# Run-time skipping of empty expert tiles in the mixture-of-experts phase, driven by per-expert token counts

A Trainium2 kernel in raw Bass for eight cores, reviewed for correctness before it was run.

## The reference

~~~python
import numpy as np
import jax
import jax.numpy as jnp
def _softmax(x, axis=-1):
    return jax.nn.softmax(x, axis=axis)
def _gelu(x):
    return jax.nn.gelu(x, approximate=True)
def _silu(x):
    return jax.nn.silu(x)
def _sigmoid(x):
    return jax.nn.sigmoid(x)
def _layernorm(x, axis=-1, eps=1e-5):
    m = jnp.mean(x, axis=axis, keepdims=True)
    v = jnp.var(x, axis=axis, keepdims=True)
    return (x - m) / jnp.sqrt(v + eps)
def _scatter_add(tgt, idx, src, axis=0):
    return tgt.at[idx].add(src)
def _segment_sum(src, seg, n):
    return jax.ops.segment_sum(src, seg, n)
kernel_name = 'mk_prb_d1_jaxref_1024_a22f3e'
def setup_inputs(seed: int = 0):
    np.random.seed(seed)
    _w = jnp.asarray
    def _L0_attn_setup():
        import jax, jax.numpy as jnp
        import numpy as np
        B, N, H = (4, 4096, 1024)
        NUM_HEADS = 16
        HEAD_DIM = H // NUM_HEADS
        EPS = 1e-05
        def _layernorm(x, g, b):
            mu = jnp.mean(x, axis=-1, keepdims=True)
            var = jnp.mean(jnp.square(x - mu), axis=-1, keepdims=True)
            return (x - mu) * jax.lax.rsqrt(var + EPS) * g + b
        key = jax.random.key(seed)
        ks = jax.random.split(key, 12)
        s = 0.02
        return {'x': jax.random.normal(ks[0], (B, N, H), dtype=jnp.float32), 'w_qkv': jax.random.normal(ks[1], (3 * H, H), dtype=jnp.float32) * s, 'b_qkv': jax.random.normal(ks[2], (3 * H,), dtype=jnp.float32) * s, 'w_g1': jax.random.normal(ks[3], (HEAD_DIM, H), dtype=jnp.float32) * s, 'b_g1': jax.random.normal(ks[4], (HEAD_DIM,), dtype=jnp.float32) * s, 'w_g2': jax.random.normal(ks[5], (H, HEAD_DIM), dtype=jnp.float32) * s, 'b_g2': jax.random.normal(ks[6], (H,), dtype=jnp.float32) * s, 'w_out': jax.random.normal(ks[7], (H, H), dtype=jnp.float32) * s, 'b_out': jax.random.normal(ks[8], (H,), dtype=jnp.float32) * s, 'ln_g': jnp.ones((H,), dtype=jnp.float32), 'ln_b': jnp.zeros((H,), dtype=jnp.float32)}
    _L0_attn_in = _L0_attn_setup()
    def _L0_ffn_setup():
        import jax, jax.numpy as jnp
        import numpy as np
        B, T, D, E, TOP_K = (4, 4096, 1024, 8, 2)
        CAPACITY_FACTOR = 1.5
        key = jax.random.key(seed)
        k1, k2, k3 = jax.random.split(key, 3)
        x = jax.random.normal(k1, (B, T, D), dtype=jnp.float32)
        Wr = jax.random.normal(k2, (E, D), dtype=jnp.float32) * 0.02
        We = jax.random.normal(k3, (E, D, D), dtype=jnp.float32) * 0.02
        return {'x': x, 'Wr': Wr, 'We': We}
    _L0_ffn_in = _L0_ffn_setup()
    _d = {
        "L0_attn_x": _L0_attn_in["x"],
        "L0_attn_w_qkv": _L0_attn_in["w_qkv"],
        "L0_attn_b_qkv": _L0_attn_in["b_qkv"],
        "L0_attn_w_g1": _L0_attn_in["w_g1"],
        "L0_attn_b_g1": _L0_attn_in["b_g1"],
        "L0_attn_w_g2": _L0_attn_in["w_g2"],
        "L0_attn_b_g2": _L0_attn_in["b_g2"],
        "L0_attn_w_out": _L0_attn_in["w_out"],
        "L0_attn_b_out": _L0_attn_in["b_out"],
        "L0_attn_ln_g": _L0_attn_in["ln_g"],
        "L0_attn_ln_b": _L0_attn_in["ln_b"],
        "L0_ffn_Wr": _L0_ffn_in["Wr"],
        "L0_ffn_We": _L0_ffn_in["We"],
    }
    _x0 = _d["L0_attn_x"]
    _d["L0_attn_x"] = jax.random.normal(jax.random.fold_in(jax.random.key(seed), 1), (8, 2048, 1024), dtype=_x0.dtype)
    del _x0
    return _d
def reference(L0_attn_x, L0_attn_w_qkv, L0_attn_b_qkv, L0_attn_w_g1, L0_attn_b_g1, L0_attn_w_g2, L0_attn_b_g2, L0_attn_w_out, L0_attn_b_out, L0_attn_ln_g, L0_attn_ln_b, L0_ffn_Wr, L0_ffn_We):
    def _L0_attn_ref(x, w_qkv, b_qkv, w_g1, b_g1, w_g2, b_g2, w_out, b_out, ln_g, ln_b):
        import jax, jax.numpy as jnp
        import numpy as np
        B, N, H = (4, 4096, 1024)
        NUM_HEADS = 16
        HEAD_DIM = H // NUM_HEADS
        EPS = 1e-05
        def _layernorm(x, g, b):
            mu = jnp.mean(x, axis=-1, keepdims=True)
            var = jnp.mean(jnp.square(x - mu), axis=-1, keepdims=True)
            return (x - mu) * jax.lax.rsqrt(var + EPS) * g + b
        b, n, hdim = x.shape
        qkv = jnp.einsum('bnh,oh->bno', x, w_qkv) + b_qkv
        q, k, v = jnp.split(qkv, 3, axis=-1)
        def split_heads(t):
            return t.reshape(b, n, NUM_HEADS, HEAD_DIM).transpose(0, 2, 1, 3)
        q, k, v = (split_heads(q), split_heads(k), split_heads(v))
        q = jax.nn.silu(q)
        k = jax.nn.softmax(k, axis=-2)
        if n <= HEAD_DIM:
            attn = jnp.einsum('bhnd,bhmd->bhnm', q, k)
            out = jnp.einsum('bhnm,bhmd->bhnd', attn, v)
        else:
            kv = jnp.einsum('bhnd,bhne->bhde', k, v)
            out = jnp.einsum('bhnd,bhde->bhne', q, kv)
        out = out.transpose(0, 2, 1, 3).reshape(b, n, hdim)
        out = _layernorm(out, ln_g, ln_b)
        gate_hidden = jnp.einsum('bnh,dh->bnd', x, w_g1) + b_g1
        gate = jax.nn.sigmoid(jnp.einsum('bnd,hd->bnh', gate_hidden, w_g2) + b_g2)
        out = out * gate
        out = jnp.einsum('bnh,oh->bno', out, w_out) + b_out
        return out
    def _L0_ffn_ref(x, Wr, We):
        import jax, jax.numpy as jnp
        import numpy as np
        B, T, D, E, TOP_K = (4, 4096, 1024, 8, 2)
        CAPACITY_FACTOR = 1.5
        Bb, Tt, Dd = x.shape
        Ee = Wr.shape[0]
        K = TOP_K
        C = int(Tt * K / Ee * CAPACITY_FACTOR) + 1
        logits = jnp.einsum('btd,ed->bte', x, Wr)
        top_vals, top_idx = jax.lax.top_k(logits, K)
        w = jax.nn.softmax(top_vals, axis=-1)
        flat_e = top_idx.reshape(Bb, Tt * K)
        oh = jax.nn.one_hot(flat_e, Ee, dtype=jnp.int32)
        pos_all = jnp.cumsum(oh, axis=1) - oh
        pos = jnp.take_along_axis(pos_all, flat_e[..., None], axis=-1)[..., 0]
        keep = pos < C
        b_idx = jnp.arange(Bb, dtype=jnp.int32)[:, None]
        dst = (b_idx * Ee + flat_e) * C + pos
        dst = jnp.where(keep, dst, Bb * Ee * C).reshape(-1)
        x_rep = jnp.repeat(x, K, axis=1).reshape(-1, Dd)
        buf = jnp.zeros((Bb * Ee * C, Dd), dtype=x.dtype).at[dst].add(x_rep, mode='drop')
        expert_in = buf.reshape(Bb, Ee, C, Dd)
        expert_out = jnp.einsum('becd,edf->becf', expert_in, We)
        gathered = jnp.take(expert_out.reshape(Bb * Ee * C, Dd), dst, axis=0, mode='fill', fill_value=0.0)
        gathered = gathered.reshape(Bb, Tt, K, Dd)
        out = jnp.einsum('btk,btkd->btd', w, gathered)
        return out
    x = L0_attn_x
    xn = _layernorm(x, axis=-1)
    x = x + _L0_attn_ref(xn, L0_attn_w_qkv, L0_attn_b_qkv, L0_attn_w_g1, L0_attn_b_g1, L0_attn_w_g2, L0_attn_b_g2, L0_attn_w_out, L0_attn_b_out, L0_attn_ln_g, L0_attn_ln_b) + _L0_ffn_ref(xn, L0_ffn_Wr, L0_ffn_We)
    return x
~~~

## The kernel before

This version passed the check below.

~~~python
import contextlib
import numpy as np
import concourse.bass as bass
import concourse.mybir as mybir
from concourse.bass_utils import run_bass_kernel_spmd
F32 = mybir.dt.float32
BF16 = mybir.dt.bfloat16
U32 = mybir.dt.uint32
I32 = mybir.dt.int32
AF = mybir.ActivationFunctionType
ALU = mybir.AluOpType
AX = mybir.AxisListType
T = 2048
D = 1024
HC = 8
NT = 16
NB = 4
E = 8
CAP = 769
ET = 7
SE = ET * 128
NSLOT = E * SE
NJE = E * ET
EPS = 1e-5
class Count:
    def __init__(self, sem):
        self.sem = sem
        self.n = 0
    def up(self, k):
        self.n += k
        return (self, self.n)
class Lane:
    def __init__(self, sem):
        self.count = Count(sem)
        self.steps = []
        self.passed = {}
    def after(self, *toks):
        for tok in toks:
            if tok is None:
                continue
            c, v = tok
            if self.passed.get(c, 0) < v:
                self.passed[c] = v
                self.steps.append((None, c, v))
    def run(self, make, *toks, sig=True):
        self.after(*toks)
        if not sig:
            self.steps.append((make, None, 0))
            return None
        self.steps.append((make, self.count, 1))
        return self.count.up(1)
    def move(self, slot, out, in_, *toks):
        self.after(*toks)
        self.steps.append((lambda eng: eng.dma_start(out=out, in_=in_), slot, 16))
        return slot.up(16)
    def play(self, eng):
        for make, c, v in self.steps:
            if make is None:
                eng.wait_ge(c.sem, v)
            elif c is None:
                make(eng)
            else:
                make(eng).then_inc(c.sem, v)
def build_nc():
    nc = bass.Bass("TRN2", target_bir_lowering=False)
    def din(n, s):
        return nc.dram_tensor(n, s, F32, kind="ExternalInput").ap()
    x_tm = din("x_tm", [T, D])
    wq_t = din("wq_t", [D, D])
    wk_t = din("wk_t", [D, D])
    wv_t = din("wv_t", [D, D])
    wo_t = din("wo_t", [D, D])
    wg1_t = din("wg1_t", [D, 64])
    wg2_t = din("wg2_t", [64, D])
    wr_t = din("wr_t", [D, E])
    we = din("we", [E, D, D])
    bq_d = din("bq_d", [128, HC])
    bk_d = din("bk_d", [128, HC])
    bg1_d = din("bg1_d", [64, 1])
    bg2_d = din("bg2_d", [128, HC])
    bv_d = din("bv_d", [128, D])
    bo_d = din("bo_d", [128, D])
    gam_d = din("gam", [128, HC])
    bet_d = din("bet", [128, HC])
    ltri_d = din("ltri", [128, 128])
    ident_d = din("ident", [128, 128])
    y = nc.dram_tensor("y", [T, D], F32, kind="ExternalOutput").ap()
    xn_d = nc.dram_tensor("xn_d", [T, D], BF16, kind="Internal").ap()
    tab_d = nc.dram_tensor("tab_d", [NSLOT + 128, 1], U32, kind="Internal").ap()
    eo_d = nc.dram_tensor("eo_d", [NSLOT + 128, D], BF16, kind="Internal").ap()
    with contextlib.ExitStack() as ctx:
        def sb(n, s, d):
            return ctx.enter_context(nc.sbuf_tensor(n, s, d))
        def counter(n):
            return Count(ctx.enter_context(nc.semaphore(n)))
        xnt = sb("xnt", [128, NT * D], BF16)
        vq = sb("vq", [128, NT * D], BF16)
        stage = sb("stage", [128, NT * D], BF16)
        wring = [sb(f"wr{i}", [128, HC * D], BF16) for i in range(3)]
        wlate = sb("wlate", [128, 2 * HC * D], BF16)
        wsl = [w[:] for w in wring] + [wlate[:, 0:HC * D], wlate[:, HC * D:2 * HC * D]]
        wv3 = [w.rearrange("p (c o) -> p c o", c=HC) for w in wsl]
        xnT = xnt[:].rearrange("p (c t) -> p c t", c=HC)
        zT = xnT
        v_sb = vq[:].rearrange("p (n d) -> p n d", n=NT)
        qT = vq[:].rearrange("p (c t) -> p c t", c=HC)
        def cut(region, at, n, d=BF16):
            k = 2 if d == F32 else 1
            a = region[:, at // 2: at // 2 + n * k]
            return a.bitcast(d) if d != BF16 else a
        KB = 1024
        xf = [cut(wlate, (16 + i * 4) * KB, D, F32) for i in range(4)]
        xhi = [cut(stage, i * 2 * KB, D) for i in range(4)]
        lo = [cut(stage, (8 + i * 2) * KB, D) for i in range(2)]
        xloT = [cut(stage, (12 + i * 2) * KB, D).rearrange("p (c k) -> p c k", c=HC)
                for i in range(2)]
        xnf = [cut(stage, (16 + i * 4) * KB, D, F32) for i in range(2)]
        xg = [cut(stage, i * 2 * KB, D) for i in range(4)]
        xgT = [cut(stage, (8 + i * 2) * KB, D).rearrange("p (c k) -> p c k", c=HC)
               for i in range(3)]
        eo = [cut(stage, (14 + i * 2) * KB, D) for i in range(3)]
        n_sb = [cut(stage, (20 + i * 2) * KB, D) for i in range(4)]
        gate = [cut(stage, (28 + i) * KB, 512) for i in range(2)]
        t1 = [cut(stage, (30 + i) * KB, 512) for i in range(2)]
        xb = [cut(vq, i * 4 * KB, D, F32) for i in range(5)]
        g0 = [cut(vq, (20 + i * 2) * KB, D) for i in range(2)]
        g1 = [cut(vq, (24 + i * 2) * KB, D) for i in range(2)]
        bo_sb = cut(vq, 28 * KB, D, F32)
        bv_sb = sb("bv_sb", [128, D], F32)
        gh = sb("gh", [64, T], BF16)
        wg1_sb = sb("wg1_sb", [128, HC, 64], BF16)
        wg2_sb = sb("wg2_sb", [64, D], BF16)
        wr_f = sb("wr_f", [128, HC, E], F32)
        wr_hl = sb("wr_hl", [128, HC, 2 * E], BF16)
        ident = sb("ident_sb", [128, 128], BF16)
        ltri = sb("ltri_sb", [128, 128], BF16)
        ones = sb("ones", [128, 128], BF16)
        bq_sb = sb("bq_sb", [128, HC], F32)
        bk_sb = sb("bk_sb", [128, HC], F32)
        bg1_sb = sb("bg1_sb", [64, 1], F32)
        bg2_sb = sb("bg2_sb", [128, HC], F32)
        gam_sb = sb("gam_sb", [128, HC], F32)
        bet_sb = sb("bet_sb", [128, HC], F32)
        eps_sb = sb("eps_sb", [128, 1], F32)
        half_sb = sb("half_sb", [128, 1], F32)
        bst = sb("bst", [128, 2, 2, 6], F32)
        mv = sb("mv", [128, 2, 2], F32)
        sd = sb("sd", [128, 2], F32)
        rs = sb("rs", [128, 2], F32)
        nmr = sb("nmr", [128, 2], F32)
        eT = [sb(f"eT{i}", [128, 512], BF16) for i in range(3)]
        e_sb = [sb(f"e_sb{i}", [128, 512], BF16) for i in range(2)]
        kv_sb = sb("kv_sb", [128, HC, 128], BF16)
        kacc = sb("kacc", [128, 128], F32)
        nm = sb("nm", [128, 32], F32)
        nb = sb("nb", [128, 32], F32)
        zs = sb("zs", [128, 32], F32)
        mn = sb("mn", [128, HC], F32)
        sbs = sb("sbs", [128, 32], F32)
        zw = sb("zw", [128, 4], F32)
        zt = sb("zt", [128, 1], F32)
        rz = sb("rz", [128, 1], F32)
        sr = sb("sr", [128, 4], F32)
        lr2 = sb("lr2", [128, NT, 2 * E], F32)
        lg = sb("lg", [128, NT, E], F32)
        mx = sb("mx", [128, NT, 8], F32)
        mi = sb("mi", [128, NT, 8], U32)
        ef = sb("ef", [128, 2, NT], F32)
        io_i = sb("io_i", [128, E], I32)
        io_f = sb("io_f", [128, E], F32)
        oh = sb("oh", [128, 2, NT * E], F32)
        hb = sb("hb", [128, NT * E], BF16)
        dd = sb("dd", [128, NT], F32)
        ex = sb("ex", [128, NT], F32)
        wt = sb("wt", [128, 2, NT], F32)
        ctmp = sb("ctmp", [128, 2, NT * E], F32)
        cpos = sb("cpos", [128, NT * E], F32)
        pos = sb("pos", [128, 2, NT], F32)
        over = sb("over", [128, 2, NT], F32)
        slot_f = sb("slot_f", [128, 2, NT], F32)
        away = sb("away", [128, 2, NT], F32)
        slot = sb("slot", [128, 2 * NT], U32)
        pz_i = sb("pz_i", [128, 2], I32)
        pz_f = sb("pz_f", [128, 2], F32)
        tid = sb("tid", [128, NT], I32)
        pos_i = sb("pos_i", [128, 2 * NT], I32)
        prow = sb("prow", [128, 2 * NT], I32)
        pcol = sb("pcol", [128, 2 * NT], I32)
        trow_f = sb("trow_f", [128, 2, NT], F32)
        tcol_f = sb("tcol_f", [128, 2, NT], F32)
        trow = sb("trow", [128, 2 * NT], U32)
        tabs = sb("tabs", [128, NJE], U32)
        tz = sb("tz", [128, NJE + 1], U32)
        with nc.psum_tensor("PS", [128, 4096], F32) as PS:
            bank = [PS[:, 512 * b: 512 * (b + 1)] for b in range(8)]
            bankh = [b.bitcast(BF16) for b in bank]
            btok = [None] * 8
            PE = Lane(ctx.enter_context(nc.semaphore("s_pe")))
            DV = Lane(ctx.enter_context(nc.semaphore("s_dv")))
            AC = Lane(ctx.enter_context(nc.semaphore("s_ac")))
            GP = Lane(ctx.enter_context(nc.semaphore("s_gp")))
            SP = Lane(ctx.enter_context(nc.semaphore("s_sp")))
            def mm(out, l, r, start, stop, *toks, sig=False):
                return PE.run(lambda e: e.matmul(out, l, r, start=start, stop=stop),
                              *toks, sig=sig)
            def tr(out, in_, *toks, sig=False):
                return PE.run(lambda e: e.transpose(out, in_, ident[:]), *toks, sig=sig)
            def act(out, in_, func, *toks, bias=0.0, scale=1.0, acc=None):
                if acc is None:
                    return AC.run(lambda e: e.activation(out, in_, func, bias=bias, scale=scale),
                                  *toks)
                return AC.run(lambda e: e.activation(out, in_, func, bias=bias, scale=scale,
                                                     accum_out=acc), *toks)
            def tcopy(lane, out, in_, *toks):
                if lane is AC:
                    return AC.run(lambda e: e.copy(out, in_), *toks)
                return lane.run(lambda e: e.tensor_copy(out, in_), *toks)
            def tt(lane, out, a, b, op, *toks):
                return lane.run(lambda e: e.tensor_tensor(out, a, b, op), *toks)
            def ts(lane, out, a, s1, op0, s2, op1, *toks):
                if op1 is None:
                    return lane.run(lambda e: e.tensor_scalar(out, a, s1, None, op0=op0), *toks)
                return lane.run(lambda e: e.tensor_scalar(out, a, s1, s2, op0=op0, op1=op1),
                                *toks)
            def stt(lane, out, a, s, b, op0, op1, *toks):
                return lane.run(lambda e: e.scalar_tensor_tensor(out, a, s, b, op0=op0, op1=op1),
                                *toks)
            def mset(lane, out, v, *toks):
                return lane.run(lambda e: e.memset(out, v), *toks)
            c_small = counter("c_small")
            c_smal2 = counter("c_smal2")
            c_x = [counter(f"c_x{i}") for i in range(4)]
            c_w = [counter(f"c_w{i}") for i in range(5)]
            c_wb = counter("c_wb")
            c_xd = [counter(f"c_xd{i}") for i in range(4)]
            def load_x(t, *toks):
                return SP.move(c_x[t % 4], xf[t % 4], x_tm[128 * t:128 * (t + 1), :], *toks)
            x_tok = {t: load_x(t) for t in range(4)}
            for dst, src in ((wr_f[:], wr_t.rearrange("(c p) e -> p c e", p=128)),
                             (bk_sb[:], bk_d), (bq_sb[:], bq_d), (bg1_sb[:], bg1_d),
                             (bg2_sb[:], bg2_d), (gam_sb[:], gam_d), (bet_sb[:], bet_d),
                             (bv_sb[:], bv_d)):
                t_small = AC.move(c_small, dst, src)
            mset(DV, eps_sb[:], EPS)
            mset(DV, half_sb[:], -0.5)
            mset(DV, ones[:], 1.0)
            t_const = mset(DV, kv_sb[:], 0.0)
            t_zero = AC.move(counter("c_zero"), eo_d[NSLOT:NSLOT + 128, :],
                             kv_sb[:].rearrange("p c k -> p (c k)"), t_const)
            GP.move(c_smal2, ident[:], ident_d)
            GP.move(c_smal2, ltri[:], ltri_d)
            tk = {}
            t_sm2 = GP.move(c_smal2, wr_hl[:, :, 0:E], wr_t.rearrange("(c p) e -> p c e", p=128))
            def w_half(slot, src, h, *toks):
                return GP.move(c_w[slot] if h == 0 else c_wb, wv3[slot][:, :, 512 * h:512 * (h + 1)],
                               src.rearrange("(c p) o -> p c o", p=128)[:, :, 512 * h:512 * (h + 1)],
                               *toks)
            def w_load(slot, src, *toks):
                return GP.move(c_w[slot], wv3[slot], src.rearrange("(c p) o -> p c o", p=128), *toks)
            t_wv = [w_half(0, wv_t, 0), w_half(0, wv_t, 1)]
            GP.run(lambda e: e.iota(io_i[:], [[1, E]], base=0, channel_multiplier=0))
            GP.run(lambda e: e.iota(pz_i[:], [[0, 2]], base=NSLOT, channel_multiplier=1))
            t_iota = GP.run(lambda e: e.iota(tid[:], [[128, NT]], base=0, channel_multiplier=1))
            t_tz = mset(GP, tz[:], 0)
            tk["tab0"] = SP.move(counter("c_tz"), tab_d.rearrange("(p j) o -> p (j o)", p=128),
                                 tz[:], t_tz)
            t_wk = w_load(1, wk_t)
            c_wg = counter("c_wg")
            GP.move(c_wg, wg1_sb[:], wg1_t.rearrange("(c p) o -> p c o", p=128))
            t_wg = GP.move(c_wg, wg2_sb[:], wg2_t)
            t_wq = w_load(2, wq_t)
            t_wrlo = tt(DV, wr_hl[:, :, E:2 * E], wr_f[:], wr_hl[:, :, 0:E], ALU.subtract,
                        t_small, t_sm2)
            tcopy(DV, io_f[:], io_i[:], t_iota)
            t_iof = tcopy(DV, pz_f[:], pz_i[:])
            stat = {}
            xnf_tok = {}
            hi_tok = {}
            lo_tok = {}
            evh = {}
            evl = {}
            trl = {}
            trh = {}
            xd_tok = {}
            rt = {}
            v_tok = {}
            def h_stats(t):
                s = t % 2
                b0 = DV.run(lambda e: e.bn_stats(bst[:, s, 0, :], xf[t % 4][:, 0:512]),
                            x_tok[t], stat.get(t - 2))
                b1 = DV.run(lambda e: e.bn_stats(bst[:, s, 1, :], xf[t % 4][:, 512:1024]))
                m = DV.run(lambda e: e.bn_aggr(mv[:, s, :], bst[:, s, :, :].rearrange(
                    "p a b -> p (a b)")), b1)
                q = act(sd[:, s:s + 1], mv[:, s, 1:2], AF.Sqrt, m, t_const,
                        bias=eps_sb[:, 0:1])
                r = DV.run(lambda e: e.reciprocal(rs[:, s:s + 1], sd[:, s:s + 1]), q)
                n = ts(DV, nmr[:, s:s + 1], mv[:, s, 0:1], rs[:, s:s + 1], ALU.mult,
                       -1.0, ALU.mult, r)
                xnf_tok[t] = act(xnf[s], xf[t % 4], AF.Identity, n, lo_tok.get(t - 2),
                                 bias=nmr[:, s:s + 1], scale=rs[:, s:s + 1])
                stat[t] = xnf_tok[t]
                if t + 4 < NT:
                    x_tok[t + 4] = load_x(t + 4, xnf_tok[t])
            def h_hi(t):
                hi_tok[t] = tcopy(DV, xhi[t % 4], xnf[t % 2], xnf_tok[t], trh.get(t - 4),
                                  lo_tok.get(t - 4), xd_tok.get(t - 4))
                lo_tok[t] = tt(GP, lo[t % 2], xnf[t % 2], xhi[t % 4], ALU.subtract,
                               hi_tok[t], trl.get(t - 2))
                xd_tok[t] = SP.move(c_xd[t % 4], xn_d[128 * t:128 * (t + 1), :], xhi[t % 4],
                                    hi_tok[t])
            def h_trans(t, src, b, dst, tok, after):
                for c in range(HC):
                    p = tr(bankh[b][:, 128 * c:128 * (c + 1)], src[:, 128 * c:128 * (c + 1)],
                           tok, btok[b], t_sm2, sig=(c == HC - 1))
                btok[b] = tcopy(DV, dst, bankh[b].rearrange("p (c k) -> p c k", c=HC), p, after)
                return p, btok[b]
            def h_v(t):
                for h in range(2):
                    b = 3 + 2 * (t % 2) + h
                    for c in range(HC):
                        p = mm(bank[b], xnT[:, c, 128 * t:128 * (t + 1)],
                               wv3[0][:, c, 512 * h:512 * (h + 1)], c == 0, c == HC - 1,
                               t_wv[h], evh[t], btok[b], sig=(c == HC - 1))
                    v_tok[t] = btok[b] = tcopy(AC, v_sb[:, t, 512 * h:512 * (h + 1)], bank[b], p)
            def h_router(t):
                lgt = bank[7][:, 16 * t:16 * (t + 1)]
                for c in range(HC):
                    mm(lgt, xnT[:, c, 128 * t:128 * (t + 1)], wr_hl[:, c, :], c == 0, False,
                       t_wrlo)
                for c in range(HC):
                    rt[t] = mm(lgt[:, 0:E], xloT[t % 2][:, c, :], wr_hl[:, c, 0:E], False,
                               c == HC - 1, evl[t], sig=(c == HC - 1))
            h_stats(0)
            for s in range(NT + 1):
                if s + 1 < NT:
                    h_stats(s + 1)
                if s < NT:
                    h_hi(s)
                if s >= 1:
                    trl[s - 1], evl[s - 1] = h_trans(s - 1, lo[(s - 1) % 2], 2, xloT[(s - 1) % 2],
                                                     lo_tok[s - 1], rt.get(s - 3))
                    h_v(s - 1)
                if s < NT:
                    trh[s], evh[s] = h_trans(s, xhi[s % 4], s % 2, xnT[:, :, 128 * s:128 * (s + 1)],
                                        hi_tok[s], None)
                if s >= 1:
                    h_router(s - 1)
            t_xnT = evh[NT - 1]
            t_head_pe = rt[NT - 1]
            t_head_lo = evl[NT - 1]
            route = []
            def piece(f):
                route.append(f)
            def r_logits():
                a = tcopy(DV, lr2[:].rearrange("p n e -> p (n e)"), bank[7][:, 0:256], rt[NT - 1])
                btok[7] = a
                tk["lg"] = tt(DV, lg[:], lr2[:, :, 0:E], lr2[:, :, E:2 * E], ALU.add, a)
            piece(r_logits)
            def r_top(lo_t, hi_t):
                def f():
                    for t in range(lo_t, hi_t):
                        tk["mx"] = DV.run(lambda e, t=t: e.max(mx[:, t, :], lg[:, t, :]), tk["lg"])
                    for t in range(lo_t, hi_t):
                        tk["mi"] = DV.run(lambda e, t=t: e.max_index(mi[:, t, :], mx[:, t, :],
                                                                     lg[:, t, :]), tk["mx"])
                return f
            for q in range(4):
                piece(r_top(4 * q, 4 * q + 4))
            def r_onehot():
                for k in range(2):
                    a = tcopy(DV, ef[:, k, :], mi[:, :, k], tk["mi"])
                    tk["oh"] = tt(DV, oh[:, k, :].rearrange("p (n e) -> p n e", e=E),
                                  ef[:, k, :].rearrange("p (n o) -> p n o", o=1).broadcast_to(
                                      [128, NT, E]),
                                  io_f[:].rearrange("p (o e) -> p o e", o=1).broadcast_to(
                                      [128, NT, E]), ALU.is_equal, a, t_iof)
                tk["hb"] = tt(DV, hb[:], oh[:, 0, :], oh[:, 1, :], ALU.add, tk["oh"])
                tk["dd"] = tt(DV, dd[:], mx[:, :, 1], mx[:, :, 0], ALU.subtract)
            piece(r_onehot)
            def r_count():
                mm(bank[7][:, 0:128], ltri[:], hb[:], True, False, tk["hb"], btok[7], t_const)
                for s in range(1, NT):
                    p = mm(bank[7][:, 8 * s:128], ones[:], hb[:, 0:128 - 8 * s], False, s == NT - 1,
                           sig=(s == NT - 1))
                e = act(ex[:], dd[:], AF.Exp, tk["dd"])
                btok[7] = tk["cp"] = tcopy(DV, cpos[:], bank[7][:, 0:128], p)
                a = ts(DV, wt[:, 0, :], ex[:], 1.0, ALU.add, None, None, e)
                a = DV.run(lambda e: e.reciprocal(wt[:, 0, :], wt[:, 0, :]), a)
                tk["wt"] = tt(DV, wt[:, 1, :], ex[:], wt[:, 0, :], ALU.mult, a)
            piece(r_count)
            def away_to(of, c, b):
                d = ts(DV, away[:], of[:], -1.0, ALU.mult, pz_f[:, 0:1], ALU.add, c, t_iof)
                d = tt(DV, away[:], away[:], over[:], ALU.mult, d, b)
                tk["aw"] = tt(DV, of[:], of[:], away[:], ALU.add, d)
                return of[:]
            def r_table():
                p3 = "p k n -> p (k n)"
                a = tcopy(DV, pos_i[:], pos[:].rearrange(p3), tk["pos"])
                b = DV.run(lambda e: e.tensor_single_scalar(pcol[:], pos_i[:], 7,
                                                            ALU.arith_shift_right), a)
                a = DV.run(lambda e: e.tensor_single_scalar(prow[:], pos_i[:], 127,
                                                            ALU.bitwise_and), a)
                a = tcopy(DV, trow_f[:].rearrange(p3), prow[:], a)
                b = tcopy(DV, tcol_f[:].rearrange(p3), pcol[:], b)
                b = stt(DV, tcol_f[:], ef[:], float(ET), tcol_f[:], ALU.mult, ALU.add, b)
                a = stt(DV, trow_f[:], trow_f[:], float(NJE), tcol_f[:], ALU.mult, ALU.add, a, b)
                tk["ti"] = tcopy(DV, trow[:], away_to(trow_f, a, tk["ov"]).rearrange(p3), tk["aw"])
            def r_slots():
                for k in range(2):
                    tk["ct"] = tt(DV, ctmp[:, k, :], oh[:, k, :], cpos[:], ALU.mult, tk["cp"])
                a = DV.run(lambda e: e.reduce_sum(
                    pos[:].rearrange("p k n -> p (k n)"),
                    ctmp[:].rearrange("p k (n e) -> p (k n) e", e=E), axis=AX.X), tk["ct"])
                tk["pos"] = a
                b = tk["ov"] = ts(DV, over[:], pos[:], float(CAP), ALU.is_ge, None, None, a)
                c = stt(DV, slot_f[:], ef[:], float(SE), pos[:], ALU.mult, ALU.add)
                tk["si"] = tcopy(DV, slot[:], away_to(slot_f, c, b).rearrange("p k n -> p (k n)"),
                                 tk["aw"])
            piece(r_slots)
            c_sc = counter("c_sc")
            def r_scatter():
                t_tab0 = tk["tab0"]
                for t in range(NT):
                    for k in range(2):
                        GP.after(tk["ti"], t_tab0)
                        col = k * NT + t
                        GP.steps.append((lambda e, t=t, col=col: e.indirect_dma_start(
                            out=tab_d, out_offset=bass.IndirectOffsetOnAxis(
                                ap=trow[:, col:col + 1], axis=0),
                            in_=tid[:, t:t + 1].bitcast(U32), in_offset=None), c_sc, 16))
                        tk["sc"] = c_sc.up(16)
                tk["tab"] = SP.move(counter("c_tab"), tabs[:],
                                    tab_d[0:NSLOT, :].rearrange("(p j) o -> p (j o)", p=128),
                                    tk["sc"])
            piece(r_table)
            piece(r_scatter)
            t_v = v_tok[NT - 1]
            NJ = HC * NB
            nb_tok = {}
            ex_tok = {}
            et_tok = {}
            kv_pe = {}
            kf_tok = {}
            for b in range(8):
                pass
            def k_proj(j):
                ch, b = j // NB, j % NB
                bk = j % 3
                for c in range(HC):
                    p = mm(bank[bk], wv3[1][:, c, 128 * ch:128 * (ch + 1)],
                           xnT[:, c, 512 * b:512 * (b + 1)], c == 0, c == HC - 1,
                           t_wk, t_xnT, btok[bk], sig=(c == HC - 1))
                a = DV.run(lambda e: e.tensor_reduce(nm[:, j:j + 1], bank[bk], AX.X, ALU.max,
                                                     negate=True), p)
                nb_tok[j] = ts(DV, nb[:, j:j + 1], nm[:, j:j + 1], bk_sb[:, ch:ch + 1],
                               ALU.subtract, bk_sb[:, ch:ch + 1], ALU.add, a, t_small)
                ex_tok[j] = act(eT[j % 3][:], bank[bk], AF.Exp, nb_tok[j], kv_tr.get(j - 3),
                                bias=nb[:, j:j + 1], acc=zs[:, j:j + 1])
                btok[bk] = ex_tok[j]
            kv_tr = {}
            def k_trans(j):
                bk = 3 + j % 2
                for i in range(4):
                    p = tr(bankh[bk][:, 128 * i:128 * (i + 1)], eT[j % 3][:, 128 * i:128 * (i + 1)],
                           ex_tok[j], btok[bk], sig=(i == 3))
                kv_tr[j] = p
                et_tok[j] = btok[bk] = tcopy(DV, e_sb[j % 2][:], bankh[bk][:, 0:512], p,
                                             kv_pe.get(j - 2))
            def k_kv(j):
                ch, b = j // NB, j % NB
                bk = 5 + ch % 2
                for i in range(4):
                    p = mm(bank[bk][:, 128 * b:128 * (b + 1)], e_sb[j % 2][:, 128 * i:128 * (i + 1)],
                           v_sb[:, 4 * b + i, 128 * ch:128 * (ch + 1)], i == 0, i == 3,
                           et_tok[j], t_v, btok[bk] if b == 0 else None, sig=(i == 3))
                kv_pe[j] = p
                if b == NB - 1:
                    k_final(ch, bk, p)
            def k_final(ch, bk, p):
                q = slice(NB * ch, NB * ch + NB)
                a = DV.run(lambda e: e.tensor_reduce(mn[:, ch:ch + 1], nm[:, q], AX.X, ALU.min),
                           kf_tok.get(ch - 1))
                s = act(sbs[:, q], nm[:, q], AF.Exp, a, bias=mn[:, ch:ch + 1], scale=-1.0)
                a = tt(DV, zw[:], sbs[:, q], zs[:, q], ALU.mult, s)
                a = DV.run(lambda e: e.reduce_sum(zt[:], zw[:], axis=AX.X), a)
                a = DV.run(lambda e: e.reciprocal(rz[:], zt[:]), a)
                a = ts(DV, sr[:], sbs[:, q], rz[:, 0:1], ALU.mult, None, None, a)
                a = ts(DV, kacc[:], bank[bk][:, 0:128], sr[:, 0:1], ALU.mult, None, None, a, p)
                for b in range(1, NB):
                    a = stt(DV, kacc[:], bank[bk][:, 128 * b:128 * (b + 1)], sr[:, b:b + 1],
                            kacc[:], ALU.mult, ALU.add, a)
                btok[bk] = a
                for h in range(2):
                    r = slice(64 * h, 64 * h + 64)
                    kf_tok[ch] = tt(DV, kv_sb[r, ch, r], kacc[r, r],
                                    bv_sb[r, 128 * ch + 64 * h:128 * ch + 64 * h + 64], ALU.add,
                                    a, t_zero, t_small)
            for j in range(NJ + 3):
                if j < NJ:
                    k_proj(j)
                if 2 <= j < NJ + 2:
                    k_trans(j - 2)
                if j >= 3:
                    k_kv(j - 3)
                if route and j >= 1:
                    route.pop(0)()
            t_kv = kf_tok[HC - 1]
            q_tok = {}
            for j in range(NJ):
                oc, b = j // NB, j % NB
                bk = j % 4
                for c in range(HC):
                    p = mm(bank[bk], wv3[2][:, c, 128 * oc:128 * (oc + 1)],
                           xnT[:, c, 512 * b:512 * (b + 1)], c == 0, c == HC - 1,
                           t_wq, btok[bk], sig=(c == HC - 1))
                q_tok[j] = btok[bk] = act(qT[:, oc, 512 * b:512 * (b + 1)], bank[bk], AF.Silu, p,
                                          bias=bq_sb[:, oc:oc + 1])
            t_q = q_tok[NJ - 1]
            g_tok = {}
            for b in range(NB):
                bk = 4 + b % 2
                for c in range(HC):
                    p = mm(bank[bk][0:64, :], wg1_sb[:, c, :], xnT[:, c, 512 * b:512 * (b + 1)],
                           c == 0, c == HC - 1, t_wg, btok[bk], sig=(c == HC - 1))
                g_tok[b] = btok[bk] = ts(DV, gh[:, 512 * b:512 * (b + 1)], bank[bk][0:64, :],
                                         bg1_sb[:, 0:1], ALU.add, None, None, p, t_small)
            t_xn_free = p
            t_we = {}
            we_free = {}
            def load_we(e, slot, *toks):
                t_we[e] = w_load(slot, we[e:e + 1, :, :].rearrange("e a b -> (e a) b"), *toks)
            wslot = {}
            order = [3, 4, 0, 1, 2]
            for e in range(E):
                wslot[e] = order[e % 5]
            load_we(0, 3)
            load_we(1, 4, stat[NT - 1])
            load_we(2, 0, v_tok[NT - 1])
            load_we(3, 1, kv_pe[NJ - 1])
            load_we(4, 2, t_xn_free)
            n_tok = {}
            ntr = {}
            at_stat = {}
            z_tok = None
            gi = 0
            zsig = {}
            zmul = {}
            def a_out(t):
                b, i, s = t // 4, t % 4, t % 2
                for h in range(2):
                    bk = 2 * s + h
                    for c in range(4):
                        ch = 4 * h + c
                        p = mm(bank[bk][:, 128 * c:128 * (c + 1)], qT[:, ch, 128 * t:128 * (t + 1)],
                               kv_sb[:, ch, :], True, True, t_q, t_kv, btok[bk], sig=(c == 3))
                    m = DV.run(lambda e, h=h, bk=bk: e.bn_stats(bst[:, s, h, :], bank[bk]), p)
                m = DV.run(lambda e: e.bn_aggr(mv[:, s, :], bst[:, s, :, :].rearrange(
                    "p a b -> p (a b)")), m, at_stat.get(t - 2))
                a = ts(DV, sd[:, s:s + 1], mv[:, s, 1:2], EPS, ALU.add, None, None, m)
                r = tt(GP, rs[:, s:s + 1], sd[:, s:s + 1], half_sb[:], ALU.pow, a)
                n = ts(DV, nmr[:, s:s + 1], mv[:, s, 0:1], rs[:, s:s + 1], ALU.mult,
                       -1.0, ALU.mult, r)
                n_tok[t] = act(n_sb[i], PS[:, 1024 * s:1024 * (s + 1)], AF.Identity, n,
                               ntr.get(b - 1), lo_tok[NT - 1], t_head_pe, bias=nmr[:, s:s + 1], scale=rs[:, s:s + 1])
                at_stat[t] = n_tok[t]
                btok[2 * s] = btok[2 * s + 1] = n_tok[t]
                return p
            for b in range(NB):
                for i in range(4):
                    t_qfree = a_out(4 * b + i)
                for c in range(HC):
                    bk = 4 + gi % 2
                    g2 = gi % 2
                    p = mm(bank[bk], wg2_sb[0:64, 128 * c:128 * (c + 1)],
                           gh[:, 512 * b:512 * (b + 1)], True, True, g_tok[NB - 1], btok[bk],
                           sig=True)
                    zsig[gi] = btok[bk] = act(gate[g2], bank[bk], AF.Sigmoid, p, zmul.get(gi - 2),
                                              bias=bg2_sb[:, c:c + 1])
                    bk = 6 + gi % 2
                    for i in range(4):
                        p = tr(bankh[bk][:, 128 * i:128 * (i + 1)], n_sb[i][:, 128 * c:128 * (c + 1)],
                               n_tok[4 * b + i], btok[bk], sig=(i == 3))
                    ntr[b] = p
                    btok[bk] = ts(DV, t1[g2], bankh[bk][:, 0:512], gam_sb[:, c:c + 1], ALU.mult,
                                  bet_sb[:, c:c + 1], ALU.add, p, zmul.get(gi - 2))
                    zmul[gi] = tt(DV, zT[:, c, 512 * b:512 * (b + 1)], t1[g2], gate[g2], ALU.mult,
                                  btok[bk], zsig[gi], t_xn_free)
                    gi += 1
            t_z = zmul[gi - 1]
            c_xg = [counter(f"c_xg{i}") for i in range(4)]
            c_eo = [counter(f"c_eo{i}") for i in range(3)]
            xg_tok = {}
            xtr = {}
            xgt_tok = {}
            mo_pe = {}
            eo_tok = {}
            st_tok = {}
            def row0(j):
                return (j // ET) * SE + (j % ET) * 128
            def m_load(j):
                GP.after(tk["tab"], xtr.get(j - 4), *[xd_tok[t] for t in range(NT - 4, NT)])
                GP.steps.append((lambda e: e.indirect_dma_start(
                    out=xg[j % 4], out_offset=None, in_=xn_d,
                    in_offset=bass.IndirectOffsetOnAxis(ap=tabs[:, j:j + 1], axis=0)),
                    c_xg[j % 4], 16))
                xg_tok[j] = c_xg[j % 4].up(16)
            def m_trans(j):
                bk = j % 2
                for c in range(HC):
                    p = tr(bankh[bk][:, 128 * c:128 * (c + 1)], xg[j % 4][:, 128 * c:128 * (c + 1)],
                           xg_tok[j], btok[bk], sig=(c == HC - 1))
                xtr[j] = p
                xgt_tok[j] = btok[bk] = tcopy(AC, xgT[j % 3],
                                              bankh[bk].rearrange("p (c k) -> p c k", c=HC), p,
                                              mo_pe.get(j - 3))
            def m_out(j):
                e = j // ET
                for h in range(2):
                    bk = 2 + 2 * (j % 3) + h
                    for c in range(HC):
                        p = mm(bank[bk], xgT[j % 3][:, c, :],
                               wv3[wslot[e]][:, c, 512 * h:512 * (h + 1)], c == 0, c == HC - 1,
                               t_we[e], xgt_tok[j], btok[bk], sig=(c == HC - 1))
                    lane = DV if h == 0 else AC
                    eo_tok[(j, h)] = btok[bk] = tcopy(lane, eo[j % 3][:, 512 * h:512 * (h + 1)],
                                                      bank[bk], p, st_tok.get(j - 3))
                mo_pe[j] = p
                st_tok[j] = SP.move(c_eo[j % 3], eo_d[row0(j):row0(j) + 128, :], eo[j % 3],
                                    eo_tok[(j, 0)], eo_tok[(j, 1)])
                if j % ET == ET - 1:
                    if e + 5 < E:
                        load_we(e + 5, wslot[e], p)
                    elif e + 5 == E:
                        tk["wo_slot"] = wslot[e]
                        tk["wo"] = w_load(wslot[e], wo_t, p)
            for j in range(4):
                m_load(j)
            m_trans(0)
            for j in range(NJE):
                if j + 1 < NJE:
                    m_trans(j + 1)
                if j + 4 < NJE:
                    m_load(j + 4)
                m_out(j)
            t_st = [st_tok[NJE - 1], st_tok[NJE - 2], st_tok[NJE - 3]]
            c_xb = [counter(f"c_xb{i}") for i in range(5)]
            c_g0 = [counter(f"c_g0{i}") for i in range(2)]
            c_g1 = [counter(f"c_g1{i}") for i in range(2)]
            c_y = [counter(f"c_y{i}") for i in range(5)]
            t_bo = SP.move(counter("c_bo"), bo_sb, bo_d, t_qfree)
            xb_tok = {}
            xo_tok = {}
            ga = {}
            gb = {}
            r1 = {}
            y_tok = {}
            fin = {}
            def gather(done, dst, col, *toks):
                GP.after(*toks)
                GP.steps.append((lambda e: e.indirect_dma_start(
                    out=dst, out_offset=None, in_=eo_d,
                    in_offset=bass.IndirectOffsetOnAxis(ap=slot[:, col:col + 1], axis=0)),
                    done, 16))
                return done.up(16)
            def o_fetch(t):
                xb_tok[t] = SP.move(c_xb[t % 5], xb[t % 5], x_tm[128 * t:128 * (t + 1), :],
                                    t_qfree, y_tok.get(t - 5))
                ga[t] = gather(c_g0[t % 2], g0[t % 2], t, t_qfree, tk["si"], t_zero, *t_st,
                               r1.get((t - 2, 0)))
                gb[t] = gather(c_g1[t % 2], g1[t % 2], NT + t, r1.get((t - 2, 1)))
                xo_tok[t] = tt(GP, xb[t % 5], xb[t % 5], bo_sb, ALU.add, xb_tok[t], t_bo)
            def o_sum(t):
                a = stt(DV, xb[t % 5], g0[t % 2], wt[:, 0, t:t + 1], xb[t % 5], ALU.mult, ALU.add,
                        ga[t], xo_tok[t], tk["wt"])
                r1[(t, 0)] = a
                r1[(t, 1)] = stt(DV, xb[t % 5], g1[t % 2], wt[:, 1, t:t + 1], xb[t % 5], ALU.mult,
                                 ALU.add, gb[t], a)
            o_fetch(0)
            o_fetch(1)
            for t in range(NT):
                o_sum(t)
                if t + 2 < NT:
                    o_fetch(t + 2)
                s = t % 4
                for h in range(2):
                    bk = 2 * s + h
                    for c in range(HC):
                        p = mm(bank[bk], zT[:, c, 128 * t:128 * (t + 1)],
                               wv3[tk["wo_slot"]][:, c, 512 * h:512 * (h + 1)], c == 0, c == HC - 1,
                               tk["wo"], t_z, btok[bk], sig=(c == HC - 1))
                a = tt(DV, xb[t % 5], PS[:, 1024 * s:1024 * (s + 1)], xb[t % 5], ALU.add,
                       p, r1[(t, 1)])
                btok[2 * s] = btok[2 * s + 1] = a
                y_tok[t] = AC.move(c_y[t % 5], y[128 * t:128 * (t + 1), :], xb[t % 5], a)
            for t in range(NT - 5, NT):
                AC.after(y_tok[t])
            with nc.Block() as block:
                @block.tensor
                def _(eng):
                    PE.play(eng)
                @block.vector
                def _(eng):
                    DV.play(eng)
                @block.scalar
                def _(eng):
                    AC.play(eng)
                @block.sync
                def _(eng):
                    SP.play(eng)
                @block.gpsimd
                def _(eng):
                    GP.play(eng)
    return nc
_NC_CACHE = None
def kernel(L0_attn_x, L0_attn_w_qkv, L0_attn_b_qkv, L0_attn_w_g1, L0_attn_b_g1,
           L0_attn_w_g2, L0_attn_b_g2, L0_attn_w_out, L0_attn_b_out, L0_attn_ln_g,
           L0_attn_ln_b, L0_ffn_Wr, L0_ffn_We):
    global _NC_CACHE
    def f(a):
        return np.asarray(a, np.float32)
    def tr(a):
        return np.ascontiguousarray(f(a).T)
    def cols(a):
        return np.ascontiguousarray(f(a).reshape(HC, 128).T)
    def rows(a):
        return np.ascontiguousarray(np.broadcast_to(f(a)[None, :], (128, D)))
    x = f(L0_attn_x)
    w_qkv = f(L0_attn_w_qkv)
    b_qkv = f(L0_attn_b_qkv)
    shared = {
        "wq_t": tr(w_qkv[0:D]),
        "wk_t": tr(w_qkv[D:2 * D]),
        "wv_t": tr(w_qkv[2 * D:3 * D]),
        "wg1_t": tr(L0_attn_w_g1),
        "wg2_t": tr(L0_attn_w_g2),
        "wo_t": tr(L0_attn_w_out),
        "wr_t": tr(L0_ffn_Wr),
        "we": np.ascontiguousarray(f(L0_ffn_We)),
        "bq_d": cols(b_qkv[0:D]),
        "bk_d": cols(b_qkv[D:2 * D]),
        "bv_d": rows(b_qkv[2 * D:3 * D]),
        "bg1_d": np.ascontiguousarray(f(L0_attn_b_g1)[:, None]),
        "bg2_d": cols(L0_attn_b_g2),
        "bo_d": rows(L0_attn_b_out),
        "gam": cols(L0_attn_ln_g),
        "bet": cols(L0_attn_ln_b),
        "ltri": np.triu(np.ones((128, 128), np.float32), 1),
        "ident": np.eye(128, dtype=np.float32),
    }
    in_maps = []
    for b in range(8):
        m = dict(shared)
        m["x_tm"] = np.ascontiguousarray(x[b])
        in_maps.append(m)
    if _NC_CACHE is None:
        _NC_CACHE = build_nc()
    res = run_bass_kernel_spmd(_NC_CACHE, in_maps, core_ids=list(range(8)))
    return np.stack([np.asarray(r["y"], np.float32) for r in res.results], axis=0)
~~~

## The change

Each expert owns seven 128-row tiles, but with about 512 tokens per expert the last tiles are usually empty. The change sums the one-hot routing matrix on TensorE to get each expert's token count and loads the eight counts into registers on four engines. Tiles 4 to 6 of every expert then sit inside an `If` on that count. When a tile is skipped, the `Else` arm raises the same semaphores by the same amounts, so every statically computed wait value stays valid.

~~~diff
--- before.py
+++ after.py
@@ -52,12 +52,35 @@
     def move(self, slot, out, in_, *toks):
         self.after(*toks)
         self.steps.append((lambda eng: eng.dma_start(out=out, in_=in_), slot, 16))
         return slot.up(16)
-    def play(self, eng):
+    @contextlib.contextmanager
+    def when(self, key, floor):
+        outer, known, at = self.steps, dict(self.passed), {}
+        self.steps = []
+        yield
         for make, c, v in self.steps:
+            if make is not None and c is not None:
+                at[c] = at.get(c, 0) + v
+        skip = [(c, c.n - k, k) for c, k in at.items()]
+        outer.append((("when", key, floor, self.steps, skip), None, 0))
+        self.steps = outer
+        self.passed = known
+    def play(self, eng, steps=None, vals=None):
+        for make, c, v in (self.steps if steps is None else steps):
             if make is None:
                 eng.wait_ge(c.sem, v)
+            elif isinstance(make, tuple) and make[0] == "read":
+                vals = [eng.value_load(make[1][0:1, k:k + 1]) for k in range(E)]
+            elif isinstance(make, tuple):
+                _, key, floor, body, skip = make
+                with eng.If(vals[key] > floor):
+                    self.play(eng, body, vals)
+                with eng.Else():
+                    for d, base, k in skip:
+                        if base > 0:
+                            eng.wait_ge(d.sem, base)
+                        eng.sem_inc(d.sem, k)
             elif c is None:
                 make(eng)
             else:
                 make(eng).then_inc(c.sem, v)
@@ -190,8 +213,9 @@
         tcol_f = sb("tcol_f", [128, 2, NT], F32)
         trow = sb("trow", [128, 2 * NT], U32)
         tabs = sb("tabs", [128, NJE], U32)
         tz = sb("tz", [128, NJE + 1], U32)
+        cnt_i = sb("cnt_i", [128, E], I32)
         with nc.psum_tensor("PS", [128, 4096], F32) as PS:
             bank = [PS[:, 512 * b: 512 * (b + 1)] for b in range(8)]
             bankh = [b.bitcast(BF16) for b in bank]
             btok = [None] * 8
@@ -382,9 +406,13 @@
                 for s in range(1, NT):
                     p = mm(bank[7][:, 8 * s:128], ones[:], hb[:, 0:128 - 8 * s], False, s == NT - 1,
                            sig=(s == NT - 1))
                 e = act(ex[:], dd[:], AF.Exp, tk["dd"])
-                btok[7] = tk["cp"] = tcopy(DV, cpos[:], bank[7][:, 0:128], p)
+                for s in range(NT):
+                    q = mm(bank[7][:, 128:128 + E], ones[:], hb[:, 8 * s:8 * s + 8], s == 0,
+                           s == NT - 1, sig=(s == NT - 1))
+                tk["cp"] = tcopy(DV, cpos[:], bank[7][:, 0:128], p, q)
+                btok[7] = tk["cnt"] = tcopy(DV, cnt_i[:], bank[7][:, 128:128 + E], q)
                 a = ts(DV, wt[:, 0, :], ex[:], 1.0, ALU.add, None, None, e)
                 a = DV.run(lambda e: e.reciprocal(wt[:, 0, :], wt[:, 0, :]), a)
                 tk["wt"] = tt(DV, wt[:, 1, :], ex[:], wt[:, 0, :], ALU.mult, a)
             piece(r_count)
@@ -596,25 +624,52 @@
             eo_tok = {}
             st_tok = {}
             def row0(j):
                 return (j // ET) * SE + (j % ET) * 128
+            lanes = (PE, DV, AC, SP)
+            for lane in lanes:
+                lane.after(tk["cnt"])
+                lane.steps.append((("read", cnt_i), None, 0))
+            SURE = 4
+            @contextlib.contextmanager
+            def tile(j, *on):
+                with contextlib.ExitStack() as st:
+                    if j % ET >= SURE:
+                        for lane in on:
+                            st.enter_context(lane.when(j // ET, 128 * (j % ET)))
+                    yield
             def m_load(j):
+                m_load_now(j)
+            def m_trans(j):
+                with tile(j, PE, AC):
+                    m_trans_now(j)
+            def m_out(j):
+                with tile(j, PE, DV, AC, SP):
+                    p = m_out_now(j)
+                e = j // ET
+                if j % ET == ET - 1:
+                    if e + 5 < E:
+                        load_we(e + 5, wslot[e], p)
+                    elif e + 5 == E:
+                        tk["wo_slot"] = wslot[e]
+                        tk["wo"] = w_load(wslot[e], wo_t, p)
+            def m_load_now(j):
                 GP.after(tk["tab"], xtr.get(j - 4), *[xd_tok[t] for t in range(NT - 4, NT)])
                 GP.steps.append((lambda e: e.indirect_dma_start(
                     out=xg[j % 4], out_offset=None, in_=xn_d,
                     in_offset=bass.IndirectOffsetOnAxis(ap=tabs[:, j:j + 1], axis=0)),
                     c_xg[j % 4], 16))
                 xg_tok[j] = c_xg[j % 4].up(16)
-            def m_trans(j):
+            def m_trans_now(j):
                 bk = j % 2
                 for c in range(HC):
                     p = tr(bankh[bk][:, 128 * c:128 * (c + 1)], xg[j % 4][:, 128 * c:128 * (c + 1)],
                            xg_tok[j], btok[bk], sig=(c == HC - 1))
                 xtr[j] = p
                 xgt_tok[j] = btok[bk] = tcopy(AC, xgT[j % 3],
                                               bankh[bk].rearrange("p (c k) -> p c k", c=HC), p,
                                               mo_pe.get(j - 3))
-            def m_out(j):
+            def m_out_now(j):
                 e = j // ET
                 for h in range(2):
                     bk = 2 + 2 * (j % 3) + h
                     for c in range(HC):
@@ -626,14 +681,9 @@
                                                       bank[bk], p, st_tok.get(j - 3))
                 mo_pe[j] = p
                 st_tok[j] = SP.move(c_eo[j % 3], eo_d[row0(j):row0(j) + 128, :], eo[j % 3],
                                     eo_tok[(j, 0)], eo_tok[(j, 1)])
-                if j % ET == ET - 1:
-                    if e + 5 < E:
-                        load_we(e + 5, wslot[e], p)
-                    elif e + 5 == E:
-                        tk["wo_slot"] = wslot[e]
-                        tk["wo"] = w_load(wslot[e], wo_t, p)
+                return p
             for j in range(4):
                 m_load(j)
             m_trans(0)
             for j in range(NJE):
~~~

## The check

The check is the build for the chip, then a run in the instruction-level simulator with its race detector on. The run must end, and the outputs must be finite and agree with the reference within bounds. The ways it can end:

A. it passes
B. a data race: two accesses to the same memory (SBUF, PSUM or DRAM) that nothing orders, a PSUM bank conflict among them
C. a semaphore race: a wait that different increments can meet, or an increment or clear that is not ordered with a wait and can change what the wait sees
D. deadlock or hang: instructions wait on each other for ever, whether the build finds the cycle, the simulator stops, or the run times out
E. NaN or inf turns up in an output or on the way
F. wrong values: finite, but they differ from the reference by more than the check allows
G. a read of memory that was never written or still holds another tile's data, or an access out of bounds
H. the build refuses the kernel: no space, an operand or instruction that the hardware rules do not allow, or a check of the builder such as low-precision accumulation
I. the chip stops the program with an error

## The review, before the run

**Counts.** `ones` times `hb[:, 8 * s:8 * s + 8]`, summed over 16 blocks, gives each expert's total on every partition. Positions run from 0 to count-1, so tile i holds rows exactly when count > 128·i, which matches `lane.when(j // ET, 128 * (j % ET))`. There are 4096 assignments over 8 experts, a mean of 512. Tile 4 runs for some experts, while tiles 5 (>640) and 6 (>768) should nearly always be skipped.

**PSUM bank 7.** The second chain starts only after the first has stopped. Its start clears written bits for the bank, not data, as the Trainium skill's PSUM page says. The `cpos` copy waits on both `p` and `q`, so VectorE does not read while TensorE still writes. `btok[7]` becomes the later VectorE token. Safe.

**Register reads.** Every lane runs `lane.after(tk["cnt"])` before reading, and `cnt_i` is written once. All four engines therefore branch alike.

**Increment totals.** A skipped `m_trans` adds PE 1 and AC 1. A skipped `m_out` adds PE 2, DV 1, AC 1 and 16 on `c_eo[j % 3]`. `skip` records exactly these and first waits for `base`. Restoring `self.passed = known` stops a wait inside the body from counting as done outside it.

**Buffers behind one lane's own count.**
- The `xgT` slots wait on `mo_pe`, a PE count. Waiting for `base` proves the earlier matmuls finished. Safe.
- The banks wait on the same DV or AC lane that last read them. Safe.
- `eo` waits on `st_tok`. SP waits for the previous store on that counter before `sem_inc`. Safe.
- The weight reload waits on the PE token `p`, and PE is in order. Safe.
- The final gathers wait on the last token of each of the three `c_eo` counters. Slots of kept tokens point only into tiles that ran, so unwritten `eo_d` rows are not fetched.

**`xg`, the place that deserves the least trust.** GP is not among the conditional lanes, and `m_load(j)` always issues its gather. The only consumer wait for that gather is `xg_tok[j]`, inside `m_trans_now(j)`, which now sits in the `If` arm. The `Else` arm waits for PE's own `base` and nothing else, then raises PE's count to `xtr[j]`.

The next user of the slot, `m_load(j + 4)`, waits on `xtr.get(j - 4)`. In the old code that token carried "gather j has landed", because the transposes had waited for it. After a skip it no longer does.

Take j = 5, slot `xg[1]`, counter `c_xg[1]`. Gathers 1, 5 and 9 bring it to 16, 32 and 48. With tile 5 skipped, nobody waits for 32. PE posts `xtr[5]`, GP issues gather 9 into `xg[1]`, and nothing places gather 5's write before gather 9's.

Both gathers come from the GP queue, but the Trainium skill's DMA page says two DMAs through the same engine or queue are not ordered and that the completion semaphore is the only order. GP's other waits (`xtr` of earlier tiles, `tk["tab"]`, and `p` for the weights) do not imply `c_xg[1] >= 32`. The pair 6 and 10 is alike, and so on for later experts.

PE's later wait for 48 needs both gathers, so the count itself is unambiguous. In time, gather 5 is issued several tiles earlier and almost certainly lands first, so values should be right. A detector that follows ordering rather than timing should still report two unordered writes to `xg`. A repair is to wait for `xg_tok[j]` in PE's skip arm.

**Deadlock.** The skip arms wait only for the engine's own earlier signals or earlier stores. No cycle was found.

**Remaining doubt.** The detector may treat same-queue gathers as ordered, in which case the kernel passes. The builder may also refuse `sem_inc` by 16 or the branches.

A 0.27, B 0.56, C 0.05, D 0.03, E 0.01, F 0.01, G 0.02, H 0.04, I 0.01

Forecast: B

## The result

The version failed with a data race.

~~~text
RaceCondition: Single-core race (core 0)
WRITE(stage) without proper synchronization with prior op WRITE(stage) that updates c_xg0 to 32, but this WRITE only waited on c_xg0 >= 16. Both are SDMA packets (numbered per (queue, engine) ring, over the whole run, in the order their producers registered them): prior is packets on SWDGE queue 0 (qPoolDynamic) engines 0,1,2,3,4,5,6,7,8,9,10,11,12,13,14,15 (#50 on engine 0); current is packets on SWDGE queue 0 (qPoolDynamic) engines 0,1,2,3,4,5,6,7,8,9,10,11,12,13,14,15 (#54 on engine 0): same ring (engine 0), but no packet from #50 up to (not including) #54 carries DMB or WB, and a bit on th [cut]
Prior Instruction I-7515 :  PL DMACopy out=[dt.bfloat16@stage_set:[[16384, 128], [1, 1024]]] in=[dt.bfloat16@xn_d_set:[[1024, 2048], [1, 1024]], dt.uint32@tabs_set+4:[[56, 128], [1, 1]], R[Pool_last_index]] queue=qPoolDynamic mode=Copy oob_is_err=True cce_op=AluOpType.bypass single_packet=False ant_dge_precooked=False  update:S[c_xg0]+=16
Current Instruction I-7527 :  PL DMACopy out=[dt.bfloat16@stage_set:[[16384, 128], [1, 1024]]] in=[dt.bfloat16@xn_d_set:[[1024, 2048], [1, 1024]], dt.uint32@tabs_set+8:[[56, 128], [1, 1]], R[Pool_last_index]] queue=qPoolDynamic mode=Copy oob_is_err=True cce_op=AluOpType.bypass single_packet=False ant_dge_precooked=False  update:S[c_xg0]+=16
~~~

## The repair

A later version passed the same check. Against the failing version:

~~~diff
--- before.py
+++ after.py
@@ -653,7 +653,7 @@
                         tk["wo_slot"] = wslot[e]
                         tk["wo"] = w_load(wslot[e], wo_t, p)
             def m_load_now(j):
-                GP.after(tk["tab"], xtr.get(j - 4), *[xd_tok[t] for t in range(NT - 4, NT)])
+                GP.after(tk["tab"], xg_tok.get(j - 4), xtr.get(j - 4), *[xd_tok[t] for t in range(NT - 4, NT)])
                 GP.steps.append((lambda e: e.indirect_dma_start(
                     out=xg[j % 4], out_offset=None, in_=xn_d,
                     in_offset=bass.IndirectOffsetOnAxis(ap=tabs[:, j:j + 1], axis=0)),
~~~

## Why

The fault is a lost ordering between two gathers into the same `xg` slot. `xg[j % 4]` is a piece of `stage`, and `m_load_now(j)` writes it on the GP queue for every j. GP is not among the conditional lanes, so the gather is issued even when the tile is skipped.

Before the change, one indirect chain protected the slot. `m_trans(j)` made PE wait for `xg_tok[j]`, and its last transpose raised PE's count to `xtr[j]`. `m_load(j + 4)` waited for that count through `xtr.get(j - 4)`. The token therefore carried two facts: the transposes had read the slot, and the gather before them had landed.

The change puts `m_trans_now(j)` under `with tile(j, PE, AC)`. When the tile is skipped, PE plays the `Else` arm: `eng.wait_ge(d.sem, base)`, then `eng.sem_inc(d.sem, k)`. That `base` is PE's own earlier count. The wait for `xg_tok[j]` is in the arm that did not run, so `xtr[j]` no longer says anything about the gather.

The message names the pair. Counter `c_xg0` serves j = 0, 4, 8, and so on, and those gathers raise it to 16, 32 and 48. The prior instruction I-7515 takes its indices from `tabs_set+4` and raises the counter to 32, so it is gather 4. The current one, I-7527, uses `tabs_set+8`, so it is gather 8.

Tile 4 is the first conditional tile, since 4 % 7 = 4 reaches `SURE = 4`. It runs only if expert 0's count exceeds 512. The report that the second write "only waited on c_xg0 >= 16" fits a skip: PE had waited for gather 0 in `m_trans_now(0)`, and nothing waited for 32. Packets #50 and #54 on engine 0 are also four apart, which fits gathers 4 to 7 followed by 8. The two share a ring, but the report says no packet between them carries DMB or WB. It therefore does not count queue order as an order.

The repair changes one line, adding `xg_tok.get(j - 4)` to `GP.after` in `m_load_now`. GP now waits for the previous gather of the slot to reach its full count before issuing the next one, whichever arm PE took. For j = 8 that is `c_xg0` at 32. `xtr.get(j - 4)` stays, because it still keeps the new gather behind the transposes when the tile did run.

This cures the fault, because the wait is a real completion wait. The added wait closes no cycle, because it waits only for a DMA that GP issued earlier. The count reads, the second matmul chain, the `If`/`Else` arms and the `sem_inc` amounts are the same in the passing version, so with the added wait they pass the check as they stand.

Some things are not settled. Expert 0's count is not printed, so the skip of tile 4 is inferred. The run stopped at its first report, so the pairs 5/9 and 6/10 follow from the code alone. Nothing shows whether any output value was wrong. The message is cut at its end.

## On a chip

It could do harm on a chip: the Trainium skill's DMA page says that two DMAs on one engine and queue are not ordered in their writes, so bytes of gather 4 could land over those of gather 8, and tile 8 would then multiply the wrong rows with no error raised. No chip run is shown. Since gather 4 is issued four gathers earlier, the bad order may be rare.

## The review in hindsight

The review forecast the right letter and cause. The deciding step was to ask what `xtr[j]` had carried besides the count of the transposes: "In the old code that token carried "gather j has landed", because the transposes had waited for it. After a skip it no longer does." It then checked other waits on GP (it did not name the `xd_tok` waits, which do not cover the gather either) and the DMA ordering rule.

The worked example holds, but it is not the earliest pair. The review chose j = 5 on slot 1 and went on to the pair 6 and 10; of tile 4 it had said only, under the counts, "Tile 4 runs for some experts". Tile 4 is conditional too, and with expert 0 at 512 or fewer it is the first exposed gather. The tool reported the pair 4 and 8 on slot 0.

No run is shown of the repair the review proposed, a wait in PE's skip arm. The repair shown puts the wait on GP, the engine that issues the gathers.

## What to carry to other kernels

When work becomes conditional, list every wait inside the skipped body and ask which other engines relied on it indirectly. Raising the same semaphore by the same amount keeps the counts right, but it does not pass on the ordering that those waits gave. If a producer still runs while its consumer is skipped, check that the next write to that buffer still waits for the producer's own completion count, as well as for the consumer's reads when the consumer did run. Issuing two DMAs on the same queue does not by itself give this order, and the report above did not accept it for these two gathers.
